# Transformer block: layer norm, windowed attention, top-2 experts, GELU feed-forward

A Trainium2 kernel in Tile, and a series of changes to it. Each change is traced through the code, then its result is given.

The kernel normalises the input, routes each token to two of eight experts and gathers expert inputs into units of one or two 128-row tiles. Steps 0 to 33 run 34 units that always execute, interleaved with windowed attention for the first 32 steps; units 34 to 38 run under `tc.If(flags[b] > 0)`. Most matmul results go through seven one-bank PSUM slots of tag `bank`, and expert outputs are stored to the DRAM table `done`. A closing loop over eight groups of 512 rows runs the dense feed-forward, gathers expert rows from `done` by `slot` and stores the sums, the last group's after the loop. Ordering comes from dependencies recorded per tile, and from slots that pass on once their tile's last access is over.

## The inputs

The reference program's inputs, by name, type and shape:

~~~text
L0_attn_x: float32 [1, 4096, 256]
L0_attn_Wq: float32 [256, 256]
L0_attn_bq: float32 [256]
L0_attn_Wk: float32 [256, 256]
L0_attn_bk: float32 [256]
L0_attn_Wv: float32 [256, 256]
L0_attn_bv: float32 [256]
L0_attn_Wo: float32 [256, 256]
L0_attn_bo: float32 [256]
L0_attn_gamma: float32 [256]
L0_attn_beta: float32 [256]
L0_attn_W1: float32 [256, 1024]
L0_attn_b1: float32 [1024]
L0_attn_W2: float32 [1024, 256]
L0_attn_b2: float32 [256]
L0_ffn_gate_w: float32 [8, 256]
L0_ffn_gate_b: float32 [8]
L0_ffn_up_w: float32 [8, 816, 256]
L0_ffn_up_b: float32 [8, 816]
L0_ffn_gp_w: float32 [8, 816, 256]
L0_ffn_gp_b: float32 [8, 816]
L0_ffn_down_w: float32 [8, 256, 816]
L0_ffn_down_b: float32 [8, 256]
~~~

## The kernel

This version passes the check below. Parts that the changes do not touch are left out, as marked.

~~~python
from contextlib import ExitStack
import concourse.bass as bass
import concourse.tile as tile
from concourse import mybir
from concourse.masks import make_identity
from concourse._compat import with_exitstack
F32 = mybir.dt.float32
F16 = mybir.dt.float16
I32 = mybir.dt.int32
AF = mybir.ActivationFunctionType
ALU = mybir.AluOpType
AX = mybir.AxisListType
ET = mybir.EngineType
PSUM = bass.MemoryType.PSUM
P = 128
S = 4096
D = 256
DC = D // P
H = 8
DH = D // H
WIN = 64
F1 = 1024
FC1 = F1 // P
E = 8
FE = 816
FCE = -(-FE // P)
REM = FE % P
REM_UP = P // 2
FM = FE - REM
FCM = FM // P
FCH = FCM // 2
NT = S // P
G = 512
NG = S // G
TG = G // P
B = 2 * P
TB = B // P
TILES = (2 * S - E) // P + E
PAIRS = 2 * S // B
SINGLES = TILES - PAIRS * TB
MOST = S // B
MAYBE_PAIRS = (PAIRS - 2, PAIRS - 1)
MAYBE_SINGLES = (0, 1, 2)
PAIR = [(u * TB, TB, u) for u in range(PAIRS)]
SINGLE = [(PAIRS * TB + k, 1, PAIRS + k) for k in range(SINGLES)]
UNITS = [u for u in PAIR if u[2] not in MAYBE_PAIRS]
for _n, _k in enumerate(k for k in range(SINGLES) if k not in MAYBE_SINGLES):
    UNITS.insert(4 * _n + 3, SINGLE[_k])
ALWAYS = len(UNITS)
MAYBE = [SINGLE[0], PAIR[PAIRS - 2], SINGLE[1], PAIR[PAIRS - 1], SINGLE[2]]
UNITS += MAYBE
BLOCKS = len(UNITS)
GW, UW, RW, BW = 0, DC * FM, 2 * DC * FM, 2 * DC * FM + DC * P
GU = BW + 2 * FCM + 1
DN = FCE * D
HQ = 4
AHEAD = 4
WARM = 40
EPS = 1e-5
MASKED = -1e30
LOWEST = -3e38
@with_exitstack
def block_kernel(ctx: ExitStack, tc: tile.TileContext, a: dict, out: bass.AP):
# ... lines 64 to 66 left out
    def pool(stack, name, side=left, bufs=1, **kw):
        return stack.enter_context(
            tc.tile_pool(name=name, bufs=bufs, side=side, reuse_waits="tile", **kw)
        )
# ... lines 71 to 74 left out
    dram = ctx.enter_context(tc.tile_pool(name="dram", bufs=1, space=bass.MemoryType.DRAM))
    psm = ctx.enter_context(tc.tile_pool(name="psm", bufs=7, space=PSUM))
    pso = ctx.enter_context(tc.tile_pool(name="pso", bufs=1, space=PSUM))
    xnd = dram.tile([S, D], F32, tag="xnd", name="xnd")
    x1d = dram.tile([S, D], F32, tag="x1d", name="x1d")
    done = dram.tile([TILES * P, D], F32, tag="done", name="done")
    def rows(table, at, n):
        return table[at * P : (at + n) * P, :].rearrange("(t p) d -> p t d", p=P)
    def bank(name):
        return psm.tile([P, G], F32, tag="bank", name=name)
    def halves(pb):
        return pb.rearrange("p (t n) -> p t n", t=2)
    ident = const.tile([P, P], F32, tag="ident", name="ident")
# ... lines 88 to 92 left out
    def column(name, n, where=const, queue=nc.sync):
        t = where.tile([P, n], F32, tag=name, name=name)
        queue.dma_start(out=t, in_=a[name])
        return t
    def row(name, n=D, where=const, queue=nc.sync):
        t = where.tile([P, n], F32, tag=name, name=name)
        queue.dma_start(out=t, in_=a[name].partition_broadcast(P))
        return t
    def matrix(where, name, n, chunks, queue=nc.sync):
        t = where.tile([P, chunks, n], F32, tag=name, name=name)
        queue.dma_start(out=t, in_=a[name].rearrange("(c p) n -> p c n", p=P))
        return t
    slot = const.tile([P, 2, NT], I32, tag="slot", name="slot")
    share = const.tile([P, 2, NT], F32, tag="share", name="share")
    expert = const.tile([P, BLOCKS], I32, tag="expert", name="expert")
    expert_then = const.tile([P, BLOCKS], I32, tag="expert_then", name="expert_then")
    token = const.tile([P, TILES], I32, tag="token", name="token")
    used = const.tile([P, len(MAYBE)], I32, tag="used", name="used")
    mv2 = const.tile([P, NT, 2], F32, tag="mv2", name="mv2")
    def bcast(ap, n, at):
        shape = list(ap.shape)
        shape.insert(at, n)
        return ap.unsqueeze(at).to_broadcast(shape)
    eps = const.tile([P, 1], F32, tag="eps", name="eps")
    nc.gpsimd.memset(eps, EPS)
    def root_of(mv, n, name):
        y = small.tile([P, n], F32, tag=f"y{n}", name=f"y_{name}")
        nc.scalar.activation(y, mv[:, :, 1], AF.Sqrt, bias=eps)
        return y
    def rstd_of(mv, y, n, name):
        nc.vector.reciprocal(y, y)
        yield
        t = small.tile([P, n], F32, tag=f"t{n}", name=f"t_{name}")
        nc.vector.tensor_tensor(t, y, y, ALU.mult)
        yield
        nc.vector.scalar_tensor_tensor(t, mv[:, :, 1], EPS, t, ALU.add, ALU.mult)
        yield
        nc.vector.tensor_scalar(t, t, -0.5, 1.5, ALU.mult, ALU.add)
        yield
        r = small.tile([P, n], F32, tag=f"r{n}", name=f"r_{name}")
        nc.vector.tensor_tensor(r, y, t, ALU.mult)
        yield r
    def moments(mv, x, name):
        st = small.tile([P, 6], F32, tag="st", name=f"st_{name}")
        nc.vector.bn_stats(st, x)
        nc.vector.bn_aggr(mv, st)
    def expert_of(b):
        column = UNITS[b][2]
        table = expert_then if b < 2 and gus else expert
        return table[0:1, column : column + 1]
    gus, downs = {}, {}
    other = {}
    def load_gu(b):
        e = nc.sync.value_load(expert_of(b), min_val=0, max_val=E - 1)
        w = other.get(b, wexp).tile([P, GU], F32, tag="wg", name=f"wg{b}")
        nc.sync.dma_start(
            out=w, in_=a["gate_up"][bass.ds(e, 1), :, :].rearrange("e p n -> p (e n)")
        )
        return w
    def load_down(b):
        e = nc.sync.value_load(expert_of(b), min_val=0, max_val=E - 1)
        w = other.get(b, wexp).tile([P, DN], F32, tag="wd", name=f"wd{b}")
        nc.sync.dma_start(out=w, in_=a["down"][bass.ds(e, 1), :, :].rearrange("e p n -> p (e n)"))
        return w
    att = ctx.enter_context(ExitStack())
    wqkv = pool(att, "wqkv", right)
    mask = wqkv.tile([P, 3, 2 * P], F32, tag="mask", name="mask")
    first_keys = wqkv.tile([P, P], F32, tag="first_keys", name="first_keys")
    second_keys = wqkv.tile([P, P], F32, tag="second_keys", name="second_keys")
    bqs = wqkv.tile([P, DC], F32, tag="bqs", name="bqs")
    xnT = wqkv.tile([P, DC, S + 2 * WIN], F32, tag="xnT", name="xnT")
# ... lines 164 to 178 left out
    def keys(g, c):
        list(keys_(g, c))
    def queries(g, c):
        list(queries_(g, c))
    def values(b, n, early):
        list(values_(b, n, early))
    def keys_(g, c):
        n = G if g < NG else P
        if g < NG and c == 0:
            kts[g] = kv.tile([P, DC, G + P], F32, tag="kt", name=f"kt{g}", bufs=AHEAD + 1)
# ... lines 189 to 195 left out
    def queries_(g, c):
        if c == 0:
            qts[g] = kv.tile([P, DC, G], F32, tag="qt", name=f"qt{g}", bufs=AHEAD)
        pb = project(Wq, c, WIN + g * G, G, f"q{g}")
        yield
        nc.scalar.activation(
            qts[g][:, c, :], pb, AF.Identity, bias=bqs[:, c : c + 1], scale=float(DH) ** -0.5
        )
    def values_(b, n, early):
        vt = kv.tile([P, n, D], F32, tag=f"vt{n}", name=f"vt{b}", bufs=2 * AHEAD + 2 if n == 2 else 1)
# ... lines 206 to 252 left out
    with ExitStack() as early:
        route = pool(early, "route")
        def cube(name, n=1):
            shape = [P, NT, E] if n == 1 else [P, n, NT, E]
            return route.tile(shape, F32, tag=name, name=name)
        def col(name, n=1):
            shape = [P, NT] if n == 1 else [P, n, NT]
            return route.tile(shape, F32, tag=name, name=name)
        warm = small.tile([P, 1], F32, tag="warm", name="warm")
        nc.scalar.activation(warm, eps, AF.Sqrt)
        def counted(name, pattern, base, channel, shape, dtype=F32):
            whole = route.tile([P] + shape, I32, tag=f"{name}_i", name=f"{name}_i")
            nc.gpsimd.iota(whole, pattern, base=base, channel_multiplier=channel)
            t = route.tile([P] + shape, dtype, tag=name, name=name)
            nc.gpsimd.tensor_copy(t, whole)
            return t
        idx = counted("idx", [[0, NT], [1, E]], -E, 0, [NT, E])
        PAD = NT // 2
        run = [
            route.tile([P, PAD + NT, E], F16, tag=f"run{k}", name=f"run{k}") for k in range(2)
# ... lines 273 to 275 left out
        below = route.tile([P, P], F16, tag="below", name="below")
        ones = route.tile([P, P], F16, tag="ones", name="ones")
# ... lines 278 to 289 left out
        ends = [
            route.tile([P, 2, E + E], F32, tag=f"ends{k}", name=f"ends{k}") for k in range(2)
# ... lines 292 to 294 left out
        QT = NT // 2
        once = {n: counted(f"once{n}", [[1, n]], 0, 0, [n], F16) for n in (P, TILES)}
        number = counted("number", [[P, NT]], -S // 2, 1, [NT], F16)
        pair_i = route.tile([P, BLOCKS + 1], I32, tag="pair_i", name="pair_i")
# ... lines 299 to 302 left out
        pair_no = route.tile([P, BLOCKS + 1], F32, tag="pair_no", name="pair_no")
# ... lines 304 to 306 left out
        with ExitStack() as ln:
            xin = pool(ln, "xin", bufs=4)
            mvs, xs, xns, roots, scales = {}, {}, {}, {}, {}
            def load(g):
                xs[g] = xin.tile([P, TG, D], F32, tag="x", name=f"x{g}")
                nc.sync.dma_start(out=xs[g], in_=rows(a["x"], g * TG, TG))
            def scaling(g):
# ... lines 314 to 316 left out
                shift = small.tile([P, TG], F32, tag="shift", name=f"shift{g}")
# ... lines 318 to 321 left out
            def stats(g):
                pieces = scaling(g - 1) if g > 1 else iter(())
                if g < NG:
                    mvs[g] = small.tile([P, TG, 2], F32, tag="mv", name=f"mv{g}")
                    sts = small.tile([P, TG, 6], F32, tag="sts", name=f"sts{g}")
# ... lines 327 to 335 left out
            def root(g):
                roots[g] = root_of(mvs[g], TG, f"a{g}")
            def normal(g):
                r, shift = scales[g]
                xns[g] = xin.tile([P, TG, D], F32, tag="xn", name=f"xn{g}", bufs=3)
# ... lines 341 to 368 left out
            def logits(g):
# ... lines 370 to 381 left out
                lt = route.tile([P, P], F32, tag="lt", name=f"lt{g}", bufs=2)
                return lt
            def logits_by_token(g, lt):
                nc.tensor.transpose(pls[g][:, P : 2 * P], lt, ident)
            def add_bias(g):
                pl = pls.pop(g)
                nc.vector.tensor_tensor(
                    lg[:, g * TG : (g + 1) * TG, :],
                    pl[:, P : 2 * P].rearrange("p (t n) -> p t n", t=TG)[:, :, 0:E],
                    bcast(gate_b, TG, 1),
                    ALU.add,
                )
# ... lines 394 to 405 left out
            def deal(n):
                for _ in range(n):
                    list(next(todo))
# ... lines 409 to 465 left out
        def repeated(n):
            t = onehot.tile([P, n, QT], F16, tag=f"all{n}", name=f"all{n}", bufs=1)
            nc.gpsimd.tensor_copy(t, bcast(once[n], QT, 2))
            return t
        row_of, col_of = repeated(P), repeated(TILES)
        make_mask()
        reach = route.tile([P, 2, len(MAYBE)], F32, tag="reach", name="reach")
# ... lines 473 to 475 left out
        def wide(t):
            return bcast(t, E, 2)
        hots = route.tile([P, 2, NT, E], F16, tag="hots", name="hots")
# ... lines 479 to 516 left out
        counts = route.tile([P, 2, E], F32, tag="counts", name="counts")
        nc.vector.tensor_copy(counts, count[:, 0 : 2 * E].rearrange("p (k e) -> p k e", k=2))
        more = route.tile([P, 2, E, MOST], F32, tag="more", name="more")
# ... lines 520 to 524 left out
        odd = route.tile([P, E], F32, tag="odd", name="odd")
# ... lines 526 to 538 left out
        odds = route.tile([P, E + 1], F32, tag="odds", name="odds")
# ... lines 540 to 544 left out
        base = route.tile([P, E], F32, tag="base", name="base")
# ... lines 546 to 548 left out
        jump = route.tile([P, E], F32, tag="jump", name="jump")
# ... lines 550 to 561 left out
        part = route.tile([P, 2, 2, NT], I32, tag="part", name="part")
        nc.vector.tensor_scalar(part[:, 0], slot, P - 1, None, ALU.bitwise_and)
        nc.vector.tensor_scalar(part[:, 1], slot, 7, None, ALU.arith_shift_right)
        part_f = route.tile([P, 2, 2, NT], F16, tag="part_f", name="part_f")
# ... lines 566 to 568 left out
        def ended(name, numbers, n, ends_at):
            t = route.tile([P, n, E - 1], F32, tag=name, name=name)
            nc.vector.tensor_tensor(
                t, bcast(numbers, E - 1, 2), bcast(ends_at, n, 1), ALU.is_ge
            )
            return t
        def experts():
            expert_f = route.tile([P, BLOCKS], F32, tag="expert_f", name="expert_f")
            of_odd = route.tile([P, SINGLES], F32, tag="of_odd", name="of_odd")
            paired = route.tile([P, SINGLES], F32, tag="paired", name="paired")
# ... lines 579 to 600 left out
        for n in range(4):
            k, q = n // 2, slice(n % 2 * QT, (n % 2 + 1) * QT)
            in_row = onehot.tile([P, P, QT], F16, tag="in_row", name=f"in_row{n}")
# ... lines 604 to 607 left out
            in_col = onehot.tile([P, TILES, QT], F16, tag="in_col", name=f"in_col{n}")
# ... lines 609 to 632 left out
        paired_tiles = route.tile([P, 1], F32, tag="paired_tiles", name="paired_tiles")
        nc.vector.tensor_scalar(paired_tiles, pairs_to[:, E - 1 :], float(TB), None, ALU.mult)
        taken = route.tile([P, 2, len(MAYBE)], F32, tag="taken", name="taken")
# ... lines 636 to 651 left out
    def own(b, tag, shape, **kw):
        where = he
        if b >= ALWAYS:
            where, tag, kw = late, f"{tag}{b}", {}
        return where.tile(shape, F32, tag=tag, name=f"{tag}_{b}", **kw)
    def gather(b):
        x = own(b, "xs", [P, UNITS[b][1] if b >= ALWAYS else TB, D], bufs=3)
        at, n, _ = UNITS[b]
        for t in range(n):
            i = at + t
            nc.gpsimd.indirect_dma_start(
                out=x[:, t, :],
                out_offset=None,
                in_=xnd,
                in_offset=bass.IndirectOffsetOnAxis(ap=token[:, i : i + 1], axis=0),
            )
        return x
    def turned(b, x):
        pt = halves(bank(f"pts{b}"))
        n = UNITS[b][1]
        for c in range(DC):
            for t in range(n):
                nc.tensor.transpose(
                    pt[:, c, t * P : (t + 1) * P], x[:, t, c * P : (c + 1) * P], ident
                )
        xT = own(b, "xsT", [P, DC, n * P if b >= ALWAYS else B])
        nc.scalar.copy(xT[:, :, 0 : n * P], pt[:, :, 0 : n * P])
        return xT[:, :, 0 : n * P]
    def chunk_of(f, w, xT, hT, pb, gs):
        for k, at in enumerate((GW, UW)):
            for c in range(DC):
                lo = at + c * FM + f * P
                nc.tensor.matmul(
                    pb[:, k, :],
                    w[:, lo : lo + P],
                    xT[:, c, :],
                    start=(c == 0),
                    stop=(c == DC - 1),
# ... lines 690 to 694 left out
        )
    def rest_of(w, xT, hT, pb, gs):
        for c in range(DC):
            lo = RW + c * P
            nc.tensor.matmul(
                pb[:, 0, :], w[:, lo : lo + P], xT[:, c, :], start=(c == 0), stop=(c == DC - 1)
            )
        g, u, at = slice(0, REM), slice(REM_UP, REM_UP + REM), BW + 2 * FCM
        nc.scalar.activation(gs[u, :], pb[g, 0, :], AF.Identity, bias=w[g, at : at + 1])
        for t in range(hT.shape[2] // P):
            to, cols = (u if t else g), slice(t * P, (t + 1) * P)
            nc.vector.scalar_tensor_tensor(
                hT[to, FCM, cols], pb[u, 0, cols], w[u, at : at + 1], gs[u, cols], ALU.add, ALU.mult
            )
    def glu(b, f, w, xT, hT):
        n = UNITS[b][1] * P
        pb = halves(bank(f"gu{b}_{f}"))[:, :, 0:n]
        gs = he.tile([P, B], F32, tag="gs", name=f"gs{b}_{f}", bufs=3)[:, 0:n]
        chunk_of(f, w, xT, hT, pb, gs)
    def glu_rest(b, w, xT, hT):
        n = UNITS[b][1] * P
        pb = halves(bank(f"gr{b}"))[:, :, 0:n]
        gs = he.tile([P, B], F32, tag="gs", name=f"gr{b}", bufs=3)[:, 0:n]
        rest_of(w, xT, hT, pb, gs)
    def silu(hT, lo, hi, on=slice(0, P)):
        nc.scalar.activation(hT[on, lo:hi, :], hT[on, lo:hi, :], AF.Silu)
    def silu_rest(hT):
        for t in range(hT.shape[2] // P):
            silu(hT[:, :, t * P : (t + 1) * P], FCM, FCE, slice(t * REM_UP, t * REM_UP + REM))
    def results_rest(pds, w, hT):
        for t, pd in enumerate(pds):
            half = slice(t * REM_UP, (t + 1) * REM_UP)
            nc.tensor.matmul(
                pd,
                hT[half, FCM, t * P : (t + 1) * P],
                w[half, FCM * D : FCE * D],
                start=True,
                stop=False,
            )
    def results(pds, w, hT):
        for t, pd in enumerate(pds):
            for f in range(FCM):
                nc.tensor.matmul(
                    pd,
                    hT[:, f, t * P : (t + 1) * P],
                    w[:, f * D : (f + 1) * D],
                    start=False,
                    stop=(f == FCM - 1),
                )
    def blocks_of_weights(w):
        return w[:, 0 : FCM * D].rearrange("p (m e h n) -> p e h m n", e=2, h=2, n=P)
    def blocks_of_hidden(hT):
        return hT[:, 0:FCM, :].rearrange("p (m e) (t n) -> p t e m n", e=2, n=P)
    def sums_of_down(b, w):
        ts = he.tile([P, 3, FCH, P], F32, tag="ts", name=f"ts{b}", bufs=1)
        t2, t3, t4 = (ts[:, k] for k in range(3))
        m = blocks_of_weights(w)
        b11, b12, b21, b22 = m[:, 0, 0], m[:, 0, 1], m[:, 1, 0], m[:, 1, 1]
        t1 = b12
        for out_, left_, right_ in ((t3, b22, b12), (t1, b12, b11), (t2, b22, t1), (t4, b21, t2)):
            nc.gpsimd.tensor_tensor(out_, left_, right_, ALU.subtract)
        return ts
    def sums_of_experts_hidden(b, hT):
        ss = he.tile([P, 2, FCH, P], F32, tag="ss", name=f"ss{b}", bufs=1)
        s1, s2 = (ss[:, k] for k in range(2))
        m = blocks_of_hidden(hT)
        a11, a12, a21, a22 = m[:, 0, 0], m[:, 0, 1], m[:, 1, 0], m[:, 1, 1]
        nc.vector.tensor_tensor(s1, a21, a22, ALU.add)
        nc.vector.tensor_tensor(s2, s1, a11, ALU.subtract)
        nc.vector.tensor_tensor(a21, a11, a21, ALU.subtract)
        return ss
    def results_of_pair(b, pds, w, hT, ss, ts):
        n, m = blocks_of_hidden(hT), blocks_of_weights(w)
        c1, c2 = slice(0, P), slice(P, D)
# ... lines 769 to 777 left out
        shared = bank(f"sh{b}").rearrange("p (k n) -> p k n", n=P)
        product(pds[0][:, c1], n[:, 0, 1], m[:, 1, 0], stop=False)
        nc.vector.tensor_tensor(n[:, 0, 1], n[:, 0, 1], ss[:, 1], ALU.subtract)
        product(pds[1][:, c1], n[:, 1, 1], ts[:, 2])
        product(shared[:, 0], n[:, 0, 0], m[:, 0, 0], True)
        product(shared[:, 1], ss[:, 1], ts[:, 0], True)
        product(shared[:, 2], n[:, 1, 0], ts[:, 1], True)
        product(shared[:, 3], ss[:, 0], m[:, 0, 1], True)
        product(pds[0][:, c2], n[:, 0, 1], m[:, 1, 1])
        return shared
    def summed_of_pair(y, pds, shared):
        q = y.rearrange("p t (h n) -> p (t h) n", n=P)
        nc.scalar.copy(q, shared)
        yield
        nc.vector.tensor_tensor(q[:, 1], q[:, 0], q[:, 1], ALU.add)
        nc.vector.tensor_tensor(q[:, 2], q[:, 1], q[:, 2], ALU.add)
        both = q.rearrange("p (t h) n -> p h t n", h=2)
        nc.vector.tensor_tensor(both[:, 1], q[:, 1:3], bcast(q[:, 3], 2, 1), ALU.add)
        for t, pd in enumerate(pds):
            nc.vector.tensor_tensor(y[:, t, :], pd, y[:, t, :], ALU.add)
    def summed(y, pds):
        for t, pd in enumerate(pds):
            nc.vector.tensor_copy(y[:, t, :], pd)
    def down_rest(b, w, hT):
        pds = [bank(f"pe{b}_{t}")[:, 0:D] for t in range(UNITS[b][1])]
        results_rest(pds, w, hT)
        return pds
    def down(b, pds, w, hT, sums=(None, None)):
        at, n, _ = UNITS[b]
        y = he.tile([P, TB, D], F32, tag="y", name=f"y{b}")[:, 0:n, :]
        if sums[0]:
            shared = results_of_pair(b, pds, w, hT, *sums)
            yield from summed_of_pair(y, pds, shared)
        else:
            results(pds, w, hT)
            yield
            summed(y, pds)
        nc.sync.dma_start(out=rows(done, at, n), in_=y)
    def whole(b, w, wd, xT, hT, banks, gss, y):
        _, n, _ = UNITS[b]
        n_in = n * P
        for k, f in enumerate([FCM] + list(range(FCM))):
            pb = halves(banks[k % 3])[:, :, 0:n_in]
            gs = gss[k % 3][:, 0:n_in]
            if f == FCM:
                rest_of(w, xT, hT, pb, gs)
            else:
                chunk_of(f, w, xT, hT, pb, gs)
            if f == FCM:
                silu_rest(hT)
            elif f % 2:
                silu(hT, f - 1, f + 1)
        pds = [banks[k][:, 0:D] for k in (3, 1)[:n]]
        results_rest(pds, wd, hT)
        results(pds, wd, hT)
        summed(y, pds)
    def scores(i, hq):
        g = i // TG
        ps = [halves(bank(f"ps{i}_{hq}_{hh}")) for hh in range(HQ)]
        for j in range(2):
            lo = (i + j) % TG * P
            for hh in range(HQ):
                r = slice(hh * DH, (hh + 1) * DH)
                nc.tensor.matmul(
                    ps[hh][:, j, :],
                    qts[g][r, hq, lo : lo + P],
                    kts[g][r, hq, lo : lo + 2 * P],
                    start=True,
                    stop=True,
                )
        kinds = 0 if i == 0 else 1, 2 if i == NT - 2 else 1
        pr = sp.tile([P, HQ, 2, 2 * P], F32, tag="pr", name=f"pr{i}_{hq}", bufs=1)
        nm = sp.tile([P, 2, HQ], F32, tag="nm", name=f"nm{i}_{hq}")
        sums = sp.tile([P, 2, HQ], F32, tag="sums", name=f"sums{i}_{hq}")
        for hh in range(HQ):
            for j in range(2):
                nc.vector.tensor_tensor_reduce(
                    out=pr[:, hh, j, :],
                    in0=ps[hh][:, j, :],
                    in1=mask[:, kinds[j], :],
                    scale=-1.0,
                    scalar=-LOWEST,
                    op0=ALU.add,
                    op1=ALU.min,
                    accum_out=nm[:, j, hh : hh + 1],
                )
        return pr, nm, sums
    def exps(pr, nm, sums, lo, hi):
        for n in range(lo, hi):
            hh, j = n // 2, n % 2
            nc.scalar.activation(
                pr[:, hh, j, :],
                pr[:, hh, j, :],
                AF.Exp,
                bias=nm[:, j, hh : hh + 1],
                scale=-1.0,
                accum_out=sums[:, j, hh : hh + 1],
            )
    def merge(pr, hh):
        first, second = pr[:, hh, :, 0:P], pr[:, hh, :, P:]
        nc.gpsimd.tensor_tensor(first, first, second, ALU.add)
        nc.gpsimd.tensor_tensor(second, second, bcast(ident, 2, 1), ALU.mult)
    def apart(i, hq):
        xd = sp.tile([P, 2, P], F32, tag="xd", name=f"xd{i}_{hq}", bufs=1)
        of = slice(hq * P, (hq + 1) * P)
        for j in range(2):
            nc.gpsimd.tensor_tensor(
                xd[:, j, :], vts[i + j + 1][:, of], vts[i + j][:, of], ALU.subtract
            )
        return xd
    def scale(i, hq, pr, sums):
        rec = sp.tile([P, 2, HQ], F32, tag="rec", name=f"rec{i}_{hq}")
        nc.vector.reciprocal(rec, sums)
        first = pr[:, :, :, 0:P]
        nc.vector.tensor_tensor(
            first, first, bcast(rec.rearrange("p j h -> p h j"), P, 3), ALU.mult
        )
        return rec
    def scale_rest(i, hq, pr, rec, xd):
        same = sp.tile([P, 2, HQ], F32, tag="same", name=f"same{i}_{hq}")
        nc.vector.tensor_reduce(
            same.rearrange("p j h -> p h j"), pr[:, :, :, P:], AX.X, ALU.add
        )
        nc.vector.tensor_tensor(same, same, rec, ALU.mult)
        xh = xd.rearrange("p j (h d) -> p j h d", h=HQ)
        nc.gpsimd.tensor_tensor(xh, xh, bcast(same, DH, 3), ALU.mult)
# ... lines 904 to 913 left out
    def flip_rest(i, hq, xd):
        pb = halves(bank(f"pX{i}_{hq}"))
        for j in range(2):
            nc.tensor.transpose(pb[:, j, 0:P], xd[:, j, :], ident)
        added = sp.tile([P, 2, P], F32, tag="added", name=f"added{i}_{hq}", bufs=1)
        nc.scalar.activation(added, pb[:, :, 0:P], AF.Identity, bias=bv[:, hq : hq + 1])
        return added
# ... lines 921 to 931 left out
    def outputs(i, hq, po, oT, added):
        nc.vector.tensor_tensor(oT[:, :, hq, :], po[:, :, hq, :], added, ALU.add)
    def residual_load(i):
        res = sp.tile([P, 2, D], F32, tag="res", name=f"res{i}")
        nc.sync.dma_start(out=res, in_=rows(xnd, i, 2))
        return res
    def residual(i, res):
        nc.gpsimd.tensor_tensor(res, res, bcast(bo, 2, 1), ALU.add)
    def closing(i, oT, res):
        pw = halves(bank(f"wo{i}"))
        for j in range(2):
            for c in range(DC):
                nc.tensor.matmul(
                    pw[:, j, :], oT[:, j, c, :], Wo[:, c, :], start=(c == 0), stop=(c == DC - 1)
                )
        nc.vector.tensor_tensor(res, pw, res, ALU.add)
        for j in range(2):
            moments(mv2[:, i + j, :], res[:, j, :], f"b{i + j}")
        nc.sync.dma_start(out=rows(x1d, i, 2), in_=res)
    def second_loads(g):
        acc = accp.tile([P, TG, D], F32, tag="acc", name=f"acc{g}")
        x2 = accp.tile([P, TG, D], F32, tag="x2", name=f"x2_{g}", bufs=2)
        nc.sync.dma_start(out=x2, in_=rows(x1d, g * TG, TG))
        nc.sync.dma_start(out=acc, in_=rows(a["x"], g * TG, TG))
        return acc, x2
    def second_norm(g, x2):
        for t in range(TG):
            i = g * TG + t
            nc.scalar.activation(
                x2[:, t, :],
                x2[:, t, :],
                AF.Identity,
                bias=shift2[:, i : i + 1],
                scale=r2[:, i : i + 1],
            )
    def second_base(g, acc, x2):
        scaled = accp.tile([P, TG, D], F32, tag="scaled", name=f"scaled{g}", bufs=1)
        nc.vector.tensor_tensor(acc, acc, bcast(beta_b2, TG, 1), ALU.add)
        nc.vector.tensor_tensor(scaled, x2, bcast(gamma, TG, 1), ALU.mult)
        nc.vector.tensor_tensor(acc, acc, scaled, ALU.add)
    def turned2(g, x2):
        x2T = turns.tile([P, DC, G], F32, tag="x2T", name=f"x2T{g}")
        for c in range(DC):
            pt = bank(f"pt2_{g}_{c}")
            for t in range(TG):
                nc.tensor.transpose(
                    pt[:, t * P : (t + 1) * P], x2[:, t, c * P : (c + 1) * P], ident
                )
            nc.scalar.activation(
                x2T[:, c, :], pt, AF.Identity, bias=beta_c[:, c : c + 1], scale=gamma_c[:, c : c + 1]
            )
        return x2T
    def hidden(g, x2T):
        hT = hf.tile([P, FC1, G], F32, tag="hf", name=f"hf{g}")
        for f in range(FC1):
            ph = bank(f"ph{g}_{f}")
            for c in range(DC):
                nc.tensor.matmul(
                    ph,
                    W1[:, c, f * P : (f + 1) * P],
                    x2T[:, c, :],
                    start=(c == 0),
                    stop=(c == DC - 1),
                )
            nc.scalar.activation(hT[:, f, :], ph, AF.Gelu, bias=b1[:, f : f + 1])
        return hT
    FH = FC1 // 2
    F_LO, F_HI = slice(0, FH), slice(FH, FC1)
    C1, C2 = slice(0, P), slice(P, D)
    def sums_of_weights():
        b11, b12, b21, b22 = W2[:, F_LO, C1], W2[:, F_LO, C2], W2[:, F_HI, C1], W2[:, F_HI, C2]
        t1, t2, t3, t4 = (V2[:, k] for k in range(4))
        for out_, left_, right_ in ((t1, b12, b11), (t2, b22, t1), (t3, b22, b12), (t4, b21, t2)):
            nc.gpsimd.tensor_tensor(out_, left_, right_, ALU.subtract)
    def sums_of_hidden(g, hT):
        v = hf.tile([P, 4, FH, B], F32, tag="hv", name=f"hv{g}")
# ... lines 1008 to 1010 left out
        nc.vector.tensor_tensor(s2, s1, a11, ALU.subtract)
        yield v
        nc.vector.tensor_tensor(s3, a11, a21, ALU.subtract)
        nc.vector.tensor_tensor(s4, a12, s2, ALU.subtract)
        yield
        return v
    def picked(g):
        ys = []
        for i in range(g * TG, (g + 1) * TG):
            for k in range(2):
                y = got.tile([P, D], F32, tag="got", name=f"got{i}_{k}")
                nc.gpsimd.indirect_dma_start(
                    out=y,
                    out_offset=None,
                    in_=done,
                    in_offset=bass.IndirectOffsetOnAxis(ap=slot[:, k, i : i + 1], axis=0),
                )
                ys.append(y)
        return ys
    def combined(g, acc, ys):
        for n, y in enumerate(ys):
            t, k = n // 2, n % 2
            i = g * TG + t
            nc.vector.scalar_tensor_tensor(
                acc[:, t, :], y, share[:, k, i : i + 1], acc[:, t, :], ALU.mult, ALU.add
            )
    def second(g, acc, hT, v):
        t1, t2 = slice(0, 2), slice(2, 4)
        u = hf.tile([P, 2, P], F32, tag="u", name=f"u{g}")
# ... lines 1040 to 1051 left out
        def add(t, cols, pb):
            nc.vector.tensor_tensor(acc[:, t, cols], pb, acc[:, t, cols], ALU.add)
        p1 = product(1, hT[:, F_LO, 0:B], W2[:, F_LO, C1])
        nc.scalar.copy(u, p1)
        add(t1, C1, u)
        yield
        p2 = product(2, hT[:, F_HI, 0:B], W2[:, F_HI, C1])
        add(t1, C1, p2)
        yield
        p6 = product(6, v[:, 1], V2[:, 1])
        nc.vector.tensor_tensor(u, p6, u, ALU.add)
        add(t1, C2, u)
        yield
        p5 = product(5, v[:, 0], V2[:, 0])
        add(t1, C2, p5)
        add(t2, C2, p5)
        yield
        p7 = product(7, v[:, 2], V2[:, 2])
        nc.vector.tensor_tensor(u, p7, u, ALU.add)
        add(t2, C1, u)
        add(t2, C2, u)
        yield
        p3 = product(3, v[:, 3], W2[:, F_HI, C2])
        add(t1, C2, p3)
        yield
        p4 = product(4, hT[:, F_HI, B:], V2[:, 3])
        add(t2, C1, p4)
        yield
    def store(g, t, n, acc):
        nc.sync.dma_start(out=rows(out, g * TG + t, n), in_=acc[:, t : t + n, :])
    xs = {0: gather(0)}
    res = {0: residual_load(0)}
    nc.gpsimd.tensor_copy(expert_then, expert)
    downs[0], gus[1] = load_down(0), load_gu(1)
    xs[1] = gather(1)
    hTs = [he.tile([P, FCE, B], F32, tag=f"hT{k}", name=f"hT{k}", bufs=1) for k in range(2)]
    def not_of_rest():
        for hT in hTs:
            nc.gpsimd.tensor_tensor(
                hT[:, FCM, :],
                ident[:, REM : REM + 1].to_broadcast([P, B]),
                ident[:, REM_UP + REM : REM_UP + REM + 1].to_broadcast([P, B]),
                ALU.add,
            )
    xT = {}
    pos, oTs = {}, {}
    x2s = {}
    STEPS = NT
    flags = {}
    late_done = ctx.enter_context(ExitStack())
    def load_unit(b):
        if b < BLOCKS:
            with tc.If(flags[b] > 0):
                gus[b], downs[b] = load_gu(b), load_down(b)
    for b in range(ALWAYS):
        i, hq = b // 2 * 2, b % 2
        attends = b < STEPS
        hT = hTs[b % 2][:, :, 0 : UNITS[b][1] * P]
        def chunk(f):
            glu(b, f, gus[b], xT[b], hT)
        if 0 < b < ALWAYS - 2:
            xs[b + 2] = gather(b + 2)
        before = hTs[(b - 1) % 2][:, :, 0 : UNITS[b - 1][1] * P]
        if b == 0:
            xT[0] = turned(0, xs.pop(0))
        if attends:
            pr, nm, sums = scores(i, hq)
            xd = apart(i, hq)
        ts = ss = None
        if 0 < b < STEPS and UNITS[b - 1][1] > 1:
            ts = sums_of_down(b - 1, downs[b - 1])
        if 0 < b < STEPS:
            pds = down_rest(b - 1, downs[b - 1], before)
        if attends:
            exps(pr, nm, sums, 0, 3)
            merge(pr, 0)
        if ts:
            ss = sums_of_experts_hidden(b - 1, before)
        chunk(0)
        if b >= STEPS:
            pds = down_rest(b - 1, downs[b - 1], before)
            list(down(b - 1, pds, downs.pop(b - 1), before))
        if attends:
            exps(pr, nm, sums, 3, 6)
# ... lines 1136 to 1138 left out
        if attends:
            exps(pr, nm, sums, 6, 8)
            merge(pr, 3)
        if b == 0:
            not_of_rest()
        if hq == 0 and i - 2 in res:
            closing(i - 2, oTs.pop(i - 2), res.pop(i - 2))
            if i < STEPS:
                res[i] = residual_load(i)
                residual(i, res[i])
        made = iter(())
        if 0 < b < STEPS:
            made = down(b - 1, pds, downs.pop(b - 1), before, (ss, ts))
            next(made)
        if attends:
            rec = scale(i, hq, pr, sums)
            list(made)
            scale_rest(i, hq, pr, rec, xd)
        if b == 0:
            residual(0, res[0])
            xs[2] = gather(2)
        if b == STEPS:
            att.close()
            wf = pool(ctx, "wf", right)
            accp = pool(ctx, "accp", right, bufs=4)
            V2 = wf.tile([P, 4, FC1 // 2, P], F32, tag="V2", name="V2")
            W1, W2 = matrix(wf, "W1", F1, DC), matrix(wf, "W2", D, FC1)
            b1 = column("b1", FC1, wf)
            gamma, beta, b2 = (row(n, D, wf) for n in ("gamma", "beta", "b2"))
            gamma_c, beta_c = column("gamma_c", DC, wf), column("beta_c", DC, wf)
            beta_b2 = wf.tile([P, D], F32, tag="beta_b2", name="beta_b2")
            shift2 = wf.tile([P, NT], F32, tag="shift2", name="shift2")
            turns = pool(ctx, "turns", right, bufs=2)
            late = pool(late_done, "late", right)
            other.update({n: late for n in range(ALWAYS, BLOCKS, 3)})
            load_unit(ALWAYS)
            for n in range(ALWAYS, BLOCKS):
                xs[n] = gather(n)
            x2s = {n: second_loads(n) for n in range(2)}
        if b == STEPS + 1:
            sums_of_weights()
            *_, r2 = rstd_of(mv2, root_of(mv2, NT, "b"), NT, "b")
            nc.vector.scalar_tensor_tensor(shift2, mv2[:, :, 0], -1.0, r2, ALU.mult, ALU.mult)
            nc.vector.tensor_tensor(beta_b2, beta, b2, ALU.add)
        if b == ALWAYS - 1:
            load_unit(ALWAYS + 1)
        if b + 1 < ALWAYS:
            downs[b + 1] = load_down(b + 1)
        if b + 1 < ALWAYS:
            xT[b + 1] = turned(b + 1, xs.pop(b + 1))
        else:
            for n in range(ALWAYS, BLOCKS):
                xT[n] = turned(n, xs[n])
            for n in range(2):
                second_norm(n, x2s[n][1])
        g = b // TG
        if attends and g + AHEAD <= NG:
            ahead = g + AHEAD
# ... lines 1197 to 1207 left out
        if attends:
            if hq == 0:
                pos[i] = pso.tile([P, 2, DC, P], F32, tag="po", name=f"po{i}")
                oTs[i] = sp.tile([P, 2, DC, P], F32, tag="oT", name=f"oT{i}", bufs=1)
# ... lines 1212 to 1222 left out
        if attends:
            added = flip_rest(i, hq, xd)
        n = b - (ALWAYS - len(MAYBE))
        if n >= 0:
            flags[ALWAYS + n] = nc.values_load(used[0:1, n : n + 1], min_val=0, max_val=1)
        glu_rest(b, gus[b], xT[b], hT)
        silu(hT, 2, 4)
        silu_rest(hT)
        chunk(5)
        silu(hT, 4, FCM)
        if attends:
            for j, prT in enumerate((prT0, prT1)):
                weigh(i, hq, j, prT, pos[i])
            outputs(i, hq, pos[i], oTs[i], added)
        if b + 2 < ALWAYS:
            gus[b + 2] = load_gu(b + 2)
    x2Ts = {n: turned2(n, x2s[n][1]) for n in range(2)}
    for b in range(ALWAYS, BLOCKS):
        nc.gpsimd.memset(xs[b], 0.0)
    last = hTs[(ALWAYS - 1) % 2][:, :, 0 : UNITS[ALWAYS - 1][1] * P]
    pds = down_rest(ALWAYS - 1, downs[ALWAYS - 1], last)
    list(down(ALWAYS - 1, pds, downs.pop(ALWAYS - 1), last))
    load_unit(ALWAYS + 2)
    for b in range(ALWAYS, BLOCKS):
        at, n, _ = UNITS[b]
        banks = [bank(f"whole{b}_{k}") for k in range(4)]
        gss = [he.tile([P, B], F32, tag="gs", name=f"gs{b}_{k}", bufs=3) for k in range(3)]
        with tc.If(flags[b] > 0):
            whole(b, gus[b], downs[b], xT[b], hTs[b % 2][:, :, 0 : n * P], banks, gss, xs[b])
        load_unit(b + 3)
        nc.sync.dma_start(out=rows(done, at, n), in_=xs.pop(b))
    late_done.close()
    experts_done.close()
    hf = pool(ctx, "hf", right, bufs=2)
    got = pool(ctx, "got", right, bufs=8)
    second_base(0, *x2s[0])
    last = None
    def some(steps, n):
        for _ in range(n):
            next(steps, None)
    for g in range(NG):
        if g + 2 < NG:
            x2s[g + 2] = second_loads(g + 2)
        hT = hidden(g, x2Ts.pop(g))
        if g + 1 < NG:
            second_base(g + 1, *x2s[g + 1])
        if g > 0:
            acc = x2s.pop(g - 1)[0]
            combined(g - 1, acc, ys)
        if 0 < g < NG - 1:
            x2Ts[g + 1] = turned2(g + 1, x2s[g + 1][1])
        if g + 2 < NG:
            second_norm(g + 2, x2s[g + 2][1])
        ys = picked(g)
        outs = second(g - 1, acc, *last) if g > 0 else iter(())
        some(outs, 2)
        sums = sums_of_hidden(g, hT)
        last = hT, next(sums)
        some(outs, 2)
        some(sums, 1)
        some(outs, 3)
        if g > 0:
            store(g - 1, 0, TG, acc)
    acc = x2s.pop(NG - 1)[0]
    combined(NG - 1, acc, ys)
    outs = second(NG - 1, acc, *last)
    some(outs, 6)
    store(NG - 1, 0, 2, acc)
    some(outs, 1)
    store(NG - 1, 2, 2, acc)
def kernel(**inputs):
    import numpy as np
    import concourse.bacc as bacc
    from concourse.bass_utils import run_bass_kernel_spmd
    v = {k.replace("L0_attn_", "").replace("L0_ffn_", ""): np.asarray(x) for k, x in inputs.items()}
    def chunks(b, n):
        b = b.reshape(-1, n)
        b = np.pad(b, ((0, 0), (0, -n % P)))
        return b.reshape(-1, P).T
    def rows(m, n):
        m = np.pad(m, ((0, 0), (0, -m.shape[1] % P), (0, 0)))
        return m.reshape(E, -1, P, n).transpose(0, 2, 1, 3).reshape(E, P, -1)
    def rest(up, gate, behind=0.0):
        m = np.zeros((E, P, up.shape[-1]), np.float32)
        m[:, :REM] = gate[:, FM:]
        m[:, REM_UP : REM_UP + REM] = up[:, FM:]
        m[:, REM] = m[:, REM_UP + REM] = behind
        return m
    gate_up = np.concatenate(
        [
            rows(v["gp_w"][:, :FM].transpose(0, 2, 1), FM),
            rows(v["up_w"][:, :FM].transpose(0, 2, 1), FM),
            rows(rest(v["up_w"], v["gp_w"]).transpose(0, 2, 1), P),
            rows(v["gp_b"][:, :FM, None], 1),
            rows(v["up_b"][:, :FM, None], 1),
            rest(v["up_b"][:, :, None], v["gp_b"][:, :, None]),
        ],
        axis=2,
    )
    down = v["down_w"].transpose(0, 2, 1)
    down = np.concatenate(
        [
            rows(down[:, :FM], D),
            rest(down, down, v["down_b"]),
        ],
        axis=2,
    )
    laid = {
# ... lines 1331 to 1341 left out
        "gamma": v["gamma"],
        "beta": v["beta"],
        "gamma_c": chunks(v["gamma"], D),
        "beta_c": chunks(v["beta"], D),
        "b1": chunks(v["b1"], F1),
        "b2": v["b2"],
        "gate_w": np.pad(v["gate_w"].T, ((0, 0), (0, P // TG - E))),
        "gate_b": v["gate_b"],
        "gate_up": gate_up,
        "down": down,
    }
    nc = bacc.Bacc("TRN2", target_bir_lowering=False, num_devices=1)
    arrays, args = {}, {}
    for name, x in laid.items():
        x = np.ascontiguousarray(x)
        arrays[f"in_{name}"] = x
        args[name] = nc.dram_tensor(
            f"in_{name}", x.shape, mybir.dt.from_np(x.dtype), kind="ExternalInput"
        ).ap()
    out = nc.dram_tensor("out_0", (S, D), F32, kind="ExternalOutput").ap()
    with tile.TileContext(nc) as tc:
        block_kernel(tc, args, out)
    r = run_bass_kernel_spmd(nc, [arrays], core_ids=[0])
    return r.results[0]["out_0"].reshape(1, S, D)
~~~

## The check

Each version is built for the chip and then run in the instruction-level simulator with its race detector on. The run must end, and the outputs must be finite and agree with the reference within bounds. A version can fail by a data race (a PSUM bank conflict among them), a semaphore race, a deadlock, NaN or inf, wrong values, a read of memory that it has not written, or a refusal by the build. The simulator fills memory that was never written with NaN and refuses most reads of bytes that still belong to an earlier tile. Tile gives a tile its slot at its first write; tiles of one tag take their slots in the order in which the code first writes them, while other ready work may be reordered; a deadlock over slots is found when the kernel is built.

## Change 1, to the kernel above

~~~diff
--- before.py
+++ after.py
@@ -1251,10 +1251,13 @@
             whole(b, gus[b], downs[b], xT[b], hTs[b % 2][:, :, 0 : n * P], banks, gss, xs[b])
         load_unit(b + 3)
         nc.sync.dma_start(out=rows(done, at, n), in_=xs.pop(b))
+    x2s[1] = second_loads(1)
     late_done.close()
     experts_done.close()
     hf = pool(ctx, "hf", right, bufs=2)
     got = pool(ctx, "got", right, bufs=8)
+    x2T = turned2(0, x2s[0][1])
+    second_norm(1, x2s[1][1])
     second_base(0, *x2s[0])
     last = None
     def some(steps, n):
@@ -1263,14 +1266,14 @@
     for g in range(NG):
         if g + 2 < NG:
             x2s[g + 2] = second_loads(g + 2)
-        hT = hidden(g, x2Ts.pop(g))
+        hT = hidden(g, x2T)
         if g + 1 < NG:
             second_base(g + 1, *x2s[g + 1])
         if g > 0:
             acc = x2s.pop(g - 1)[0]
             combined(g - 1, acc, ys)
-        if 0 < g < NG - 1:
-            x2Ts[g + 1] = turned2(g + 1, x2s[g + 1][1])
+        if g + 1 < NG:
+            x2T = turned2(g + 1, x2s[g + 1][1])
         if g + 2 < NG:
             second_norm(g + 2, x2s[g + 2][1])
         ys = picked(g)
~~~

The change loads and normalises group 1 a second time after the conditional units, transposes group 0 again there, and lets the closing loop make each `x2T` one group ahead. Two things are to be checked: whether each `x2` tile that `turned2` reads has been normalised exactly once, and whether the two `x2` slots admit the second load of group 1 while group 0's tile still has readers.

Step 33 calls `second_norm(n, x2s[n][1])` once for groups 0 and 1. Group 0's tile then goes to `turned2` twice, which only reads it. `x2s[1] = second_loads(1)` binds a fresh tile, filled from the unnormalised rows that `closing` stored in `x1d`. `second_norm(1, x2s[1][1])` scales it before the loop, and trip 0 transposes it. Trip g normalises group g+2, and trip g+1 transposes it. Every tile is normalised once, before its transposes.

Tag `x2` has `bufs=2`, held by group 0 and the first tile of group 1. That first tile's last reader is `turned2` in `x2Ts = {...}`, ahead of the conditional units, so its slot serves the reload while group 0 keeps the other. Trip 0's load of group 2 follows group 0's last readers, `turned2(0, ...)` and `second_base(0, *x2s[0])`.

The two early `x2T` tiles have no readers, so both `turns` slots come free. Of four `acc` slots, trip g needs groups g-1 to g+2; the replaced `acc` is released after its load.

Verdict: it passes the check.

Result: the version passed the check.

## Change 2, to the kernel above

~~~diff
--- before.py
+++ after.py
@@ -813,7 +813,9 @@
             yield
             summed(y, pds)
         nc.sync.dma_start(out=rows(done, at, n), in_=y)
-    def whole(b, w, wd, xT, hT, banks, gss, y):
+    def whole_results(b, banks):
+        return [banks[k][:, 0:D] for k in (3, 1)[: UNITS[b][1]]]
+    def whole(b, w, wd, xT, hT, banks, gss):
         _, n, _ = UNITS[b]
         n_in = n * P
         for k, f in enumerate([FCM] + list(range(FCM))):
@@ -827,10 +829,14 @@
                 silu_rest(hT)
             elif f % 2:
                 silu(hT, f - 1, f + 1)
-        pds = [banks[k][:, 0:D] for k in (3, 1)[:n]]
+        pds = whole_results(b, banks)
         results_rest(pds, wd, hT)
         results(pds, wd, hT)
-        summed(y, pds)
+    def emptied(b, banks, y):
+        at, n, _ = UNITS[b]
+        summed(y, whole_results(b, banks))
+        nc.sync.dma_start(out=rows(done, at, n), in_=y)
+        yield
     def scores(i, hq):
         g = i // TG
         ps = [halves(bank(f"ps{i}_{hq}_{hh}")) for hh in range(HQ)]
@@ -948,12 +954,17 @@
         for j in range(2):
             moments(mv2[:, i + j, :], res[:, j, :], f"b{i + j}")
         nc.sync.dma_start(out=rows(x1d, i, 2), in_=res)
-    def second_loads(g):
-        acc = accp.tile([P, TG, D], F32, tag="acc", name=f"acc{g}")
+    def second_rows(g):
         x2 = accp.tile([P, TG, D], F32, tag="x2", name=f"x2_{g}", bufs=2)
         nc.sync.dma_start(out=x2, in_=rows(x1d, g * TG, TG))
+        return x2
+    def second_inputs(g):
+        acc = accp.tile([P, TG, D], F32, tag="acc", name=f"acc{g}")
         nc.sync.dma_start(out=acc, in_=rows(a["x"], g * TG, TG))
-        return acc, x2
+        return acc
+    def second_loads(g):
+        x2 = second_rows(g)
+        return second_inputs(g), x2
     def second_norm(g, x2):
         for t in range(TG):
             i = g * TG + t
@@ -1081,9 +1092,9 @@
         nc.sync.dma_start(out=rows(out, g * TG + t, n), in_=acc[:, t : t + n, :])
     xs = {0: gather(0)}
     res = {0: residual_load(0)}
+    xs[1] = gather(1)
     nc.gpsimd.tensor_copy(expert_then, expert)
     downs[0], gus[1] = load_down(0), load_gu(1)
-    xs[1] = gather(1)
     hTs = [he.tile([P, FCE, B], F32, tag=f"hT{k}", name=f"hT{k}", bufs=1) for k in range(2)]
     def not_of_rest():
         for hT in hTs:
@@ -1114,6 +1125,12 @@
         before = hTs[(b - 1) % 2][:, :, 0 : UNITS[b - 1][1] * P]
         if b == 0:
             xT[0] = turned(0, xs.pop(0))
+        if b == STEPS + 1:
+            *_, r2 = rstd_of(mv2, root_of(mv2, NT, "b"), NT, "b")
+            nc.vector.scalar_tensor_tensor(shift2, mv2[:, :, 0], -1.0, r2, ALU.mult, ALU.mult)
+            nc.vector.tensor_tensor(beta_b2, beta, b2, ALU.add)
+            for n in range(2):
+                second_norm(n, x2s[n][1])
         if attends:
             pr, nm, sums = scores(i, hq)
             xd = apart(i, hq)
@@ -1162,6 +1179,7 @@
             wf = pool(ctx, "wf", right)
             accp = pool(ctx, "accp", right, bufs=4)
             V2 = wf.tile([P, 4, FC1 // 2, P], F32, tag="V2", name="V2")
+            x2s = {n: second_rows(n) for n in range(2)}
             W1, W2 = matrix(wf, "W1", F1, DC), matrix(wf, "W2", D, FC1)
             b1 = column("b1", FC1, wf)
             gamma, beta, b2 = (row(n, D, wf) for n in ("gamma", "beta", "b2"))
@@ -1174,12 +1192,9 @@
             load_unit(ALWAYS)
             for n in range(ALWAYS, BLOCKS):
                 xs[n] = gather(n)
-            x2s = {n: second_loads(n) for n in range(2)}
+            x2s = {n: (second_inputs(n), x2) for n, x2 in x2s.items()}
         if b == STEPS + 1:
             sums_of_weights()
-            *_, r2 = rstd_of(mv2, root_of(mv2, NT, "b"), NT, "b")
-            nc.vector.scalar_tensor_tensor(shift2, mv2[:, :, 0], -1.0, r2, ALU.mult, ALU.mult)
-            nc.vector.tensor_tensor(beta_b2, beta, b2, ALU.add)
         if b == ALWAYS - 1:
             load_unit(ALWAYS + 1)
         if b + 1 < ALWAYS:
@@ -1189,8 +1204,6 @@
         else:
             for n in range(ALWAYS, BLOCKS):
                 xT[n] = turned(n, xs[n])
-            for n in range(2):
-                second_norm(n, x2s[n][1])
         g = b // TG
         if attends and g + AHEAD <= NG:
             ahead = g + AHEAD
@@ -1237,20 +1250,21 @@
         if b + 2 < ALWAYS:
             gus[b + 2] = load_gu(b + 2)
     x2Ts = {n: turned2(n, x2s[n][1]) for n in range(2)}
-    for b in range(ALWAYS, BLOCKS):
-        nc.gpsimd.memset(xs[b], 0.0)
     last = hTs[(ALWAYS - 1) % 2][:, :, 0 : UNITS[ALWAYS - 1][1] * P]
     pds = down_rest(ALWAYS - 1, downs[ALWAYS - 1], last)
-    list(down(ALWAYS - 1, pds, downs.pop(ALWAYS - 1), last))
+    made = down(ALWAYS - 1, pds, downs.pop(ALWAYS - 1), last)
+    next(made)
     load_unit(ALWAYS + 2)
     for b in range(ALWAYS, BLOCKS):
         at, n, _ = UNITS[b]
         banks = [bank(f"whole{b}_{k}") for k in range(4)]
         gss = [he.tile([P, B], F32, tag="gs", name=f"gs{b}_{k}", bufs=3) for k in range(3)]
         with tc.If(flags[b] > 0):
-            whole(b, gus[b], downs[b], xT[b], hTs[b % 2][:, :, 0 : n * P], banks, gss, xs[b])
+            whole(b, gus[b], downs[b], xT[b], hTs[b % 2][:, :, 0 : n * P], banks, gss)
+        list(made)
+        made = emptied(b, banks, xs.pop(b))
         load_unit(b + 3)
-        nc.sync.dma_start(out=rows(done, at, n), in_=xs.pop(b))
+    list(made)
     late_done.close()
     experts_done.close()
     hf = pool(ctx, "hf", right, bufs=2)
~~~

The change moves the conditional units' evacuation into an unconditional, deferred `emptied`, drops the memsets of `xs[b]`, and brings forward `second_norm`, its inputs and `gather(1)`. Two things are to be checked: whether the seven `psm` slots suffice while a unit's result banks await `emptied`, and whether `banks[3]` and `banks[1]` hold readable bytes of their own tiles whichever way `flags[b]` falls.

Pool `psm` has seven slots, and each conditional unit takes four banks. Units 34 to 38 hold 1, 2, 1, 2 and 1 tiles; `whole_results` keeps `banks[3]`, plus `banks[1]` for a pair. Unit 33 is a pair, so two banks wait while unit 34 uses four. The later totals are 1+4, 2+4, 1+4 and 2+4. The peak is six, so seven slots suffice.

Every write to unit 34's banks is inside `whole`, under `with tc.If(flags[b] > 0):`, and the flag is loaded with `min_val=0`. At zero no matmul writes `banks[3]`. `emptied` has no condition: after unit 35's block, `list(made)` reaches `nc.vector.tensor_copy(y[:, t, :], pd)` and reads `banks[3]` of unit 34. The `psm` slots served `bank` tiles during the steps and `turned2`, so those bytes still belong to an earlier tile and the read is refused.

A chip would copy stale words into `done` rows where the kernel above stores zeros, so no token's sum is harmed; only the simulator's rule is broken.

Verdict: it reads memory that it has not written, or goes out of bounds.

Result: the version read memory that it had not written, or went out of bounds.

~~~text
RuntimeError: Attempt to read data for psum tensor whole34_3_8999 (id: 710) accessed memory that's potentially conflicting with
  - pt2_1_0_8944 (line 84, id: 703)
~~~

## Change 3, to the kernel above

~~~diff
--- before.py
+++ after.py
@@ -1109,11 +1109,9 @@
         hT = hTs[b % 2][:, :, 0 : UNITS[b][1] * P]
         def chunk(f):
             glu(b, f, gus[b], xT[b], hT)
-        if 0 < b < ALWAYS - 2:
+        if b + 2 < ALWAYS:
             xs[b + 2] = gather(b + 2)
         before = hTs[(b - 1) % 2][:, :, 0 : UNITS[b - 1][1] * P]
-        if b == 0:
-            xT[0] = turned(0, xs.pop(0))
         if attends:
             pr, nm, sums = scores(i, hq)
             xd = apart(i, hq)
@@ -1122,6 +1120,8 @@
             ts = sums_of_down(b - 1, downs[b - 1])
         if 0 < b < STEPS:
             pds = down_rest(b - 1, downs[b - 1], before)
+        if b == 0:
+            xT[0] = turned(0, xs.pop(0))
         if attends:
             exps(pr, nm, sums, 0, 3)
             merge(pr, 0)
@@ -1139,8 +1139,6 @@
         if attends:
             exps(pr, nm, sums, 6, 8)
             merge(pr, 3)
-        if b == 0:
-            not_of_rest()
         if hq == 0 and i - 2 in res:
             closing(i - 2, oTs.pop(i - 2), res.pop(i - 2))
             if i < STEPS:
~~~

The change issues a `gather(2)` at the start of step 0, moves `turned(0, ...)` behind `scores`, and removes the call of `not_of_rest`. Two things are to be checked: whether the three `xs` slots serve every gather, including both of unit 2, and whether every row of `hT[:, FCM, :]` that `results_rest` reads has been written with the value the product needs.

Step 0 now gathers unit 2 at `if b + 2 < ALWAYS:` and again at `if b == 0:`. Tag `xs` has three slots, first written for units 0, 1, 2 and 2. The fourth write comes after `turned(0, ...)`, the last reader of unit 0's tile, and the first tile of unit 2 loses its only name when `xs[2]` is rebound. Slots suffice. `scores` takes four banks and `turned` a fifth of seven, still ahead of `chunk(0)`.

`rest_of` writes rows 0–47 of `hT[:, FCM, :]` for the first 128 columns and rows 64–111 for the second; `silu_rest` covers the same rows. `results_rest` reads 64 rows per half, 0–63 and 64–127. Rows 48–63 and 112–127 were filled by `not_of_rest`, with 1 in rows 48 and 112 and 0 elsewhere, and its call is gone.

Step 1 meets this first: `down_rest(b - 1, downs[b - 1], before)` multiplies rows 0–63 of `hT0`, of which 16 have not been written by their own tile. A chip is harmed too, since weight row 48 carries `down_b` and needs that 1.

Verdict: it reads memory that it has not written, or goes out of bounds.

Result: the version read memory that it had not written, or went out of bounds.

~~~text
RuntimeError: Attempt to read data for sbuf tensor hT0_1090 (id: 190) accessed memory that's potentially conflicting with
  - in_col2_947 (line 608, id: 173)
~~~

## Change 4, to the kernel above

~~~diff
--- before.py
+++ after.py
@@ -813,7 +813,9 @@
             yield
             summed(y, pds)
         nc.sync.dma_start(out=rows(done, at, n), in_=y)
-    def whole(b, w, wd, xT, hT, banks, gss, y):
+    def whole_results(b, banks):
+        return [banks[k][:, 0:D] for k in (3, 1)[: UNITS[b][1]]]
+    def whole(b, w, wd, xT, hT, banks, gss):
         _, n, _ = UNITS[b]
         n_in = n * P
         for k, f in enumerate([FCM] + list(range(FCM))):
@@ -827,10 +829,15 @@
                 silu_rest(hT)
             elif f % 2:
                 silu(hT, f - 1, f + 1)
-        pds = [banks[k][:, 0:D] for k in (3, 1)[:n]]
+        pds = whole_results(b, banks)
         results_rest(pds, wd, hT)
         results(pds, wd, hT)
-        summed(y, pds)
+    def emptied(b, banks, y):
+        at, n, _ = UNITS[b]
+        with tc.If(flags[b] > 0):
+            summed(y, whole_results(b, banks))
+        nc.sync.dma_start(out=rows(done, at, n), in_=y)
+        yield
     def scores(i, hq):
         g = i // TG
         ps = [halves(bank(f"ps{i}_{hq}_{hh}")) for hh in range(HQ)]
@@ -948,12 +955,17 @@
         for j in range(2):
             moments(mv2[:, i + j, :], res[:, j, :], f"b{i + j}")
         nc.sync.dma_start(out=rows(x1d, i, 2), in_=res)
-    def second_loads(g):
-        acc = accp.tile([P, TG, D], F32, tag="acc", name=f"acc{g}")
+    def second_rows(g):
         x2 = accp.tile([P, TG, D], F32, tag="x2", name=f"x2_{g}", bufs=2)
         nc.sync.dma_start(out=x2, in_=rows(x1d, g * TG, TG))
+        return x2
+    def second_inputs(g):
+        acc = accp.tile([P, TG, D], F32, tag="acc", name=f"acc{g}")
         nc.sync.dma_start(out=acc, in_=rows(a["x"], g * TG, TG))
-        return acc, x2
+        return acc
+    def second_loads(g):
+        x2 = second_rows(g)
+        return second_inputs(g), x2
     def second_norm(g, x2):
         for t in range(TG):
             i = g * TG + t
@@ -1081,9 +1093,9 @@
         nc.sync.dma_start(out=rows(out, g * TG + t, n), in_=acc[:, t : t + n, :])
     xs = {0: gather(0)}
     res = {0: residual_load(0)}
+    xs[1] = gather(1)
     nc.gpsimd.tensor_copy(expert_then, expert)
     downs[0], gus[1] = load_down(0), load_gu(1)
-    xs[1] = gather(1)
     hTs = [he.tile([P, FCE, B], F32, tag=f"hT{k}", name=f"hT{k}", bufs=1) for k in range(2)]
     def not_of_rest():
         for hT in hTs:
@@ -1114,6 +1126,12 @@
         before = hTs[(b - 1) % 2][:, :, 0 : UNITS[b - 1][1] * P]
         if b == 0:
             xT[0] = turned(0, xs.pop(0))
+        if b == STEPS + 1:
+            *_, r2 = rstd_of(mv2, root_of(mv2, NT, "b"), NT, "b")
+            nc.vector.scalar_tensor_tensor(shift2, mv2[:, :, 0], -1.0, r2, ALU.mult, ALU.mult)
+            nc.vector.tensor_tensor(beta_b2, beta, b2, ALU.add)
+            for n in range(2):
+                second_norm(n, x2s[n][1])
         if attends:
             pr, nm, sums = scores(i, hq)
             xd = apart(i, hq)
@@ -1162,6 +1180,7 @@
             wf = pool(ctx, "wf", right)
             accp = pool(ctx, "accp", right, bufs=4)
             V2 = wf.tile([P, 4, FC1 // 2, P], F32, tag="V2", name="V2")
+            x2s = {n: second_rows(n) for n in range(2)}
             W1, W2 = matrix(wf, "W1", F1, DC), matrix(wf, "W2", D, FC1)
             b1 = column("b1", FC1, wf)
             gamma, beta, b2 = (row(n, D, wf) for n in ("gamma", "beta", "b2"))
@@ -1174,12 +1193,9 @@
             load_unit(ALWAYS)
             for n in range(ALWAYS, BLOCKS):
                 xs[n] = gather(n)
-            x2s = {n: second_loads(n) for n in range(2)}
+            x2s = {n: (second_inputs(n), x2) for n, x2 in x2s.items()}
         if b == STEPS + 1:
             sums_of_weights()
-            *_, r2 = rstd_of(mv2, root_of(mv2, NT, "b"), NT, "b")
-            nc.vector.scalar_tensor_tensor(shift2, mv2[:, :, 0], -1.0, r2, ALU.mult, ALU.mult)
-            nc.vector.tensor_tensor(beta_b2, beta, b2, ALU.add)
         if b == ALWAYS - 1:
             load_unit(ALWAYS + 1)
         if b + 1 < ALWAYS:
@@ -1189,8 +1205,6 @@
         else:
             for n in range(ALWAYS, BLOCKS):
                 xT[n] = turned(n, xs[n])
-            for n in range(2):
-                second_norm(n, x2s[n][1])
         g = b // TG
         if attends and g + AHEAD <= NG:
             ahead = g + AHEAD
@@ -1241,16 +1255,19 @@
         nc.gpsimd.memset(xs[b], 0.0)
     last = hTs[(ALWAYS - 1) % 2][:, :, 0 : UNITS[ALWAYS - 1][1] * P]
     pds = down_rest(ALWAYS - 1, downs[ALWAYS - 1], last)
-    list(down(ALWAYS - 1, pds, downs.pop(ALWAYS - 1), last))
+    made = down(ALWAYS - 1, pds, downs.pop(ALWAYS - 1), last)
+    next(made)
     load_unit(ALWAYS + 2)
     for b in range(ALWAYS, BLOCKS):
         at, n, _ = UNITS[b]
         banks = [bank(f"whole{b}_{k}") for k in range(4)]
         gss = [he.tile([P, B], F32, tag="gs", name=f"gs{b}_{k}", bufs=3) for k in range(3)]
         with tc.If(flags[b] > 0):
-            whole(b, gus[b], downs[b], xT[b], hTs[b % 2][:, :, 0 : n * P], banks, gss, xs[b])
+            whole(b, gus[b], downs[b], xT[b], hTs[b % 2][:, :, 0 : n * P], banks, gss)
+        list(made)
+        made = emptied(b, banks, xs.pop(b))
         load_unit(b + 3)
-        nc.sync.dma_start(out=rows(done, at, n), in_=xs.pop(b))
+    list(made)
     late_done.close()
     experts_done.close()
     hf = pool(ctx, "hf", right, bufs=2)
~~~

The change defers each conditional unit's evacuation, under a second `tc.If` on the same flag, and its store into `emptied`, and brings forward `second_norm`, its inputs and `gather(1)`. Two things are to be checked: whether banks written in one `tc.If` are still their tiles' own when the second reads them, and whether the seven `psm` slots suffice with one unit's results pending during the next.

`whole(b)` fills its banks under `tc.If(flags[b] > 0)`, and `emptied` copies them under the same expression on the value that `nc.values_load` fetched in steps 29 to 33. At one, `results_rest` and `results` write exactly the banks that `whole_results` hands to `summed`. At zero neither block runs, and the store reads the zeros of `nc.gpsimd.memset(xs[b], 0.0)`. The copy is the bank's last access, so the slot stays with its tile while unit b+1 runs. A `[P, G]` F32 tile is 2 KiB, one whole bank; the Trainium skill's PSUM page confines the clearing by a group's first matmul to its own bank, so unit b+1 leaves the pending sums alone.

Unit 33 is a pair and leaves two banks pending during unit 34's four. Units 34 to 37 leave 1, 2, 1 and 2, which gives 5, 6, 5 and 6 in use. Seven slots cover the peak of six.

Step 33 computes `r2` and `shift2` just before `second_norm`, still once per tile, on `x2` rows loaded in step 32 after `closing`.

Verdict: it passes the check.

Result: the version passed the check.

## Change 5, on top of change 4

~~~diff
--- before.py
+++ after.py
@@ -834,8 +834,7 @@
         results(pds, wd, hT)
     def emptied(b, banks, y):
         at, n, _ = UNITS[b]
-        with tc.If(flags[b] > 0):
-            summed(y, whole_results(b, banks))
+        summed(y, whole_results(b, banks))
         nc.sync.dma_start(out=rows(done, at, n), in_=y)
         yield
     def scores(i, hq):
~~~

The change removes the `tc.If` in `emptied`, so that `summed` copies the result banks into `y` for every conditional unit, and keeps the earlier memsets of `xs[b]`. Two things are to be checked: whether the rows of `done` that `picked` gathers come only from units that ran, and whether the banks `summed` reads have been written by their own tiles when `flags[b]` is zero.

`picked` indexes `done` by `slot`, and `emptied` stores every conditional unit's rows. In the version it starts from, a skipped unit's rows receive the zeros of `nc.gpsimd.memset(xs[b], 0.0)`, and `combined` adds share times row. A token directed there would lose its expert's share, so correct sums draw only on units that ran. This place holds, although `summed` now overwrites those zeros before the store.

Unit 34 is a single, so `whole_results` gives only `banks[3]`. Its writers are `results_rest` and `results`, called from `whole` under `with tc.If(flags[b] > 0):`, and the flag is loaded with `min_val=0, max_val=1`. At zero the block is skipped and the tile never writes its bank. After unit 35's block, `list(made)` runs unit 34's `emptied`, and `nc.vector.tensor_copy(y[:, t, :], pd)` reads that bank unconditionally. Its slot, one of seven in `psm`, last held an earlier `bank` tile, whose bytes these still are, so the simulator refuses the read.

A chip would merely store stale words in rows that no token needs; only the simulator's rule is broken.

Verdict: it reads memory that it has not written, or goes out of bounds.

Result: the version read memory that it had not written, or went out of bounds.

~~~text
RuntimeError: Attempt to read data for psum tensor whole34_3_9004 (id: 710) accessed memory that's potentially conflicting with
  - pt2_1_0_8944 (line 84, id: 703)
~~~
